# A change to a kernel

A Trainium2 kernel in raw Bass. Each change is traced through the code before it is run; then its result is given, and at the end why.

## The inputs

From the reference program:

~~~python
kernel_name = 'mk_xattn_ffn_d2_seqx_r4_f62a4c'
~~~

The reference program's inputs, by name, type and shape:

~~~text
x: float32 [8, 256, 256]
ctx_1024: float32 [8, 256, 256]
mask_BxSxS2_bf0: bool [8, 256, 256]
L0_xattn_Wq: float32 [256, 256]
L0_xattn_bq: float32 [256]
L0_xattn_Wk: float32 [256, 256]
L0_xattn_bk: float32 [256]
L0_xattn_Wv: float32 [256, 256]
L0_xattn_bv: float32 [256]
L0_xattn_Wo: float32 [256, 256]
L0_xattn_bo: float32 [256]
L0_xattn_rel_k_table: float32 [33, 16]
L0_xattn_rel_v_table: float32 [33, 16]
L0_ffn_W_router: float32 [256, 4]
L0_ffn_W1: float32 [4, 256, 1024]
L0_ffn_b1: float32 [4, 1024]
L0_ffn_Wo: float32 [1024, 256]
L0_ffn_bo: float32 [256]
L0_ffn_ln_gamma: float32 [256]
L0_ffn_ln_beta: float32 [256]
L1_xattn_Wq: float32 [256, 256]
L1_xattn_Wk: float32 [256, 256]
L1_xattn_Wv: float32 [256, 256]
L1_xattn_Wout: float32 [256, 256]
L1_xattn_b_out: float32 [256]
L1_ffn_weight: float32 [256, 256]
~~~

## The kernel

This version passes the check below. Parts that the changes do not touch are left out, as marked.

~~~python
from contextlib import ExitStack
import numpy as np
import concourse.bass as bass
from concourse import mybir
F32 = mybir.dt.float32
BF16 = mybir.dt.bfloat16
U8 = mybir.dt.uint8
ALU = mybir.AluOpType
ACT = mybir.ActivationFunctionType
AX = mybir.AxisListType
P = 128
B, S, D = 8, 256, 256
H = 16
DK = D // H
T = S // P
C = D // P
E, I = 4, 1024
IC = I // P
R = 16
NREL = 2 * R + 1
XLO = -(P + R)
XN = 2 * (P + R)
# ... lines 23 to 29 left out
STACK = len(QPART) * DK
PAIRS = 16
QPAIRS = PAIRS // T
SLOTS = PAIRS + T
INV_AFTER = QPAIRS + 3
INV_SLOT = [INV_AFTER + 1, SLOTS - 1]
# ... lines 36 to 57 left out
def attention_steps(thread):
    out = []
    for p in range(PAIRS):
        out.append(("S", p))
        if p == QPAIRS + 2 and thread == "A":
            out += [("W", p - 3)] + [("R", j) for j in range(4)] + [("T", p - 2)]
            continue
        out += [("T", p - 2)] if p >= 2 else []
        out += [("I", 0)] if p - 2 == INV_AFTER else []
# ... lines 67 to 114 stand in the diff
             Wr, W1, b1, Wf, bf, gamma, beta, Wq1, Wk1, Wv1, Wo1, bo1, Wb, out):
    with ExitStack() as stack:
        def sb(name, shape, dt=F32):
            return stack.enter_context(nc.sbuf_tensor(name, shape, dt))
        def dram(name, shape, dt=F32):
            return nc.dram_tensor(name, shape, dt, kind="Internal").ap()
# ... lines 121 to 130 left out
        rows = sb("rows", [P, 8, D])
        BV_D, BV_O0, BV_O1, BO0, BF_, GAMMA, BETA, BO1 = range(8)
        chb = sb("chb", [P, 6, C])
        relk_st = sb("relk_st", [STACK, 3, XN], BF16)
# ... lines 135 to 140 left out
        EC0 = 2 * R
# ... lines 142 to 144 left out
        CTT = sb("CTT", [P, C, S])
        XT = sb("XT", [P, C, S])
        XO = sb("XO", [P, T, D])
        QS = sb("QS", [STACK, H, S], BF16)
# ... lines 149 to 170 left out
        wt_mem = sb("wt_mem", [P, 4096])
# ... lines 172 to 183 left out
        mx = sb("mx", [P, 2 * PAIRS])
# ... lines 185 to 189 left out
        ohT = sb("ohT", [3 * E, S], BF16)
        hold = sb("hold", [P, 1])
        am = sb("am", [P, 3, T])
        wsum = sb("wsum", [P, 2])
        def split_room(mem, at):
# ... lines 195 to 201 stand in the diff
        def bank(n):
            return PS[:, n, :]
        def halves(n, a=C):
            return bank(n).rearrange("p (c s) -> p c s", c=a)
        scr = {"A": dict(q=dram("q_scr", (3, C, P, S), BF16), k=[dram(f"k_scr{v}", (3, C, P, S), BF16) for v in range(T)]),
               "B": dict(q=dram("qb_scr", (3, C, P, S), BF16), k=[dram("kb_scr", (3, C, P, S), BF16)])}
        rv_scr = dram("rv_scr", (T, H, DK, P))
        relv_small = dram("relv_small", (3, NREL, DK))
        relv_pad = dram("relv_pad", (3, XN, DK))
        sems = {("A", n): new_sem("a_" + n) for n in PER_A}
        sems.update({("B", n): new_sem("b_" + n) for n in PER_B})
        PER = {k: (PER_A if k[0] == "A" else PER_B)[k[1]] for k in sems}
        SHIFT = {"A": 0, "P": 1, "B": -1, "a": -1, "b": -2}
# ... lines 215 to 217 left out
        big_loaded, sync_passed = new_sem("big_loaded"), new_sem("sync_passed")
# ... lines 219 to 223 left out
        def sig(ins, thread, name, by=1):
            ins.then_inc(sems[sem_of(thread, name)], by)
            raised[sem_of(thread, name)] += by
        def waiter(eng, it, off, carrier=None):
            def wait(thread, *names, n=None):
                for name in names:
                    key = sem_of(thread, name)
                    per = PER[key]
                    value = (off + SHIFT[thread] + (1 if key[0] == "B" else 0)) * per + (per if n is None else n)
                    assert n is None or 0 < n <= per, (key, n)
                    if isinstance(it, int):
                        if 0 <= it + off + SHIFT[thread] < B:
                            eng.wait_ge(sems[key], it * per + value)
                    else:
                        assert value > 0, (key, value)
                        eng.wait_ge(sems[key], it * per + value)
                        if carrier is not None:
# ... lines 241 to 254 stand in the diff
        rkpad = et_mem[0:DK, 2048:2048 + 3 * XN].rearrange("p (a b) -> p a b", a=3)
        rkres = et_mem[0:DK, 2048 + 3 * XN:2048 + 6 * XN].rearrange("p (a b) -> p a b", a=3)
        rkP = [KS[0:DK, :, :, :].rearrange("p t h s -> p (t h s)")[:, i * 3 * XN:(i + 1) * 3 * XN].rearrange("p (a b) -> p a b", a=3) for i in range(3)]
        rv3 = Z[0:NREL, 0, 0:3 * DK].rearrange("p (a d) -> p a d", a=3)
        rvb = Z[0:NREL, 1, 0:2 * DK].rearrange("p (a d) -> p a d", a=2)
        rvrow = OT[:, 0, 0:2 * DK].rearrange("p (a d) -> p a d", a=2)
        b1v = [et_mem[0:E, i * I:(i + 1) * I] for i in range(2)]
        b1bf = [QS[0:E, 4 * i:4 * i + 4, :].rearrange("p h s -> p (h s)") for i in range(3)]
# ... lines 263 to 275 left out
        def _(sp):
            for m, w in enumerate([Wq0, Wk0, Wv0, Wo0, Wq1, Wk1, Wv1, Wo1]):
                sp.dma_start(WST[:, m, :, :], w.rearrange("(o p) d -> p o d", p=P)).then_inc(w_loaded, 16)
            sp.dma_start(wb, Wb.rearrange("(o p) d -> p o d", p=P)).then_inc(w_loaded, 16)
            sp.wait_ge(rel_step, 1)
            for a in range(3):
                sp.dma_start(relv_small[a], rv3[:, a, :]).then_inc(rel_dma, 16)
            sp.wait_ge(rel_dma, 48)
            low, mid = -R - XLO + 1, NREL - 2
            for a in range(3):
                sp.dma_start(relv_pad[a, 0:low, :], relv_small[a, 0:1, :].broadcast_to([low, DK])).then_inc(rel_dma, 16)
                sp.dma_start(relv_pad[a, low:low + mid, :], relv_small[a, 1:1 + mid, :]).then_inc(rel_dma, 16)
                sp.dma_start(relv_pad[a, low + mid:XN, :], relv_small[a, NREL - 1:NREL, :].broadcast_to([XN - low - mid, DK])).then_inc(rel_dma, 16)
            sp.wait_ge(rel_dma, 48 + 144)
            def toeplitz(a, first, n):
                return bass.AP(relv_pad.tensor, (a * XN + first) * DK, [[DK, P], [1, n * DK]])
            sp.dma_start(relv_d[:, :, :].rearrange("p s d -> p (s d)"), toeplitz(0, -(P - 1) - XLO, P + 1)).then_inc(relv_tab, 16)
            sp.dma_start(relv_o[:, 0, :, :].rearrange("p s d -> p (s d)"), toeplitz(1, 1 - XLO, R + 1)).then_inc(relv_tab, 16)
            sp.dma_start(relv_o[:, 1, :, :].rearrange("p s d -> p (s d)"), toeplitz(2, -(P + R - 1) - XLO, R + 1)).then_inc(relv_tab, 16)
            sp.wait_ge(relk_done, 1)
            for j, part in enumerate(KPART):
                sp.dma_start(relk_st[j * DK:(j + 1) * DK, :, :], rkP[part]).then_inc(relv_tab, 16)
# ... lines 298 to 308 stand in the diff
                    wait(thread, "part2", "part3", n=o + 1)
                    if o < 2 or thread == "B":
                        wait({"P": "A", "B": "b"}[thread], kind + "_stacked")
                    sig(sp.dma_start(dst.rearrange("i g p t -> p (i g) t"), room[2].rearrange("p i g t -> p (i g) t")), thread, done, 16)
# ... lines 313 to 319 stand in the diff
                        wait("A", "base")
                        sig(sp.dma_start(X[:, :, :], tiles(batch_of(x, "P"))), "P", "x_loaded", 16)
                    elif (thread, step) == ("P", "part3"):
                        kind, v = [("q", 0), ("k", 0), ("k", 1)][n]
                        write("P", kind, room_a[n], scr["A"]["k"][v] if kind == "k" else scr["A"]["q"], n, ("q_written", "k0_written", "k1_written")[n])
                    elif (thread, step) == ("P", "k_stack"):
                        for v in range(T):
                            wait("P", f"k{v}_written")
# ... lines 328 to 333 stand in the diff
                        wait("A", "relv_sbuf", n=qt + 1)
                        if qt == 0:
                            wait("a", "relv_loaded")
                        for j in range(4):
                            sig(sp.dma_start(rv_scr[qt].rearrange("h d q -> d h q")[:, :, j * 2 * R:(j + 1) * 2 * R],
                                             RV[2 * R * j:2 * R * j + DK, :, :]), "A", "relv_written", 16)
                    elif (thread, step) == ("A", "relv_load"):
                        wait("A", "relv_written")
                        wait("B", "xT_psum")
                        for qt in range(T):
                            sig(sp.dma_start(RVC[:, :, qt * P:(qt + 1) * P], rv_scr[qt].rearrange("(g h) d q -> (h d) g q", g=C)), "A", "relv_loaded", 16)
                    elif (thread, step) == ("B", "mask") and n == 0:
                        wait("b", "mask_scaled")
                        sig(sp.dma_start(MK[:, :, :], tiles(batch_of(mask, "B"))), "B", "mask_loaded", 16)
                    elif (thread, step) == ("B", "part3"):
                        write("B", "kq"[n], room_b[n], scr["B"]["k"][0] if n == 0 else scr["B"]["q"], n, "kq"[n] + "_written")
                    elif (thread, step) == ("B", "l1_stack"):
# ... lines 351 to 353 left out
                        else:
                            wait("B", "q_written")
# ... lines 356 to 358 left out
                        sig(sp.dma_start(tiles(batch_of(out, "B")), FB[:, :, :]), "B", "stored", 16)
            iterations(sp, body)
            sp.wait_ge(sems["B", "stored"], (1 + B) * 16)
        @block.gpsimd
        def _(pool):
# ... lines 364 to 382 left out
            pool.wait_ge(const_made, CONSTS)
            for n, times in PER_B.items():
# ... lines 385 to 392 stand in the diff
                    sig(G.tensor_tensor(m["rs"][:, :], m["ve"][:, :], halfs[:, :], ALU.pow), thread, "rstd")
                def carry():
# ... lines 395 to 401 stand in the diff
                        power("B", 1)
                    elif (thread, step) == ("A", "scale"):
                        wait("A", "relv_loaded", "wT_sbuf")
                        sig(G.tensor_tensor(RVC.rearrange("p g (t q) -> p g t q", t=T), RVC.rearrange("p g (t q) -> p g t q", t=T),
                                            RT[:, :, :, :].rearrange("p t g q -> p g t q"), ALU.mult), "A", "relv_scaled")
                    elif (thread, step) == ("P", "base"):
                        wait("P", "x_loaded")
                        wait("A", "x1_ready")
                        sig(add_row(XO, X, BO0), "P", "base")
                    elif (thread, step) == ("A", "copy"):
                        wait("B", "k_psum", "v_psum")
                        wait("A", "ctxT_sbuf")
                        carry()
                        sig(G.tensor_copy(CTB[:, :, :], CTT[:, :, :]), "A", "ctx_copied")
                    elif (thread, step) == ("B", "ffn_xT"):
                        wait("B", "xn_ready", n=1)
                        wait("b", "stored")
                        sig(add_row(FB, XNB, BF_), "B", "ffn_base")
                    elif (thread, step) == ("B", "ffn_end"):
                        wait("B", "x2_ready")
                        sig(add_row(FB, Z, BO1), "B", "base")
                    elif (thread, step) == ("B", "mask") and n == 1:
                        wait("B", "mask_loaded")
                        wait("b", "masked")
                        carry()
                        sig(G.tensor_scalar(MA[:, :, :], MK[:, :, :], MASKED, None, ALU.mult), "B", "mask_scaled")
                        wait("B", "mask_scaled")
                        carry()
                        for t in range(T):
                            sig(G.affine_select(out=MA[:, t, :], in_=MA[:, t, :], compare_op=ALU.is_ge, fill=MASKED,
                                                base=t * P, pattern=[[-1, S]], channel_multiplier=1), "B", "mask_ready")
            iterations(pool, body)
        @block.scalar
        def _(act):
# ... lines 436 to 438 left out
            for a, r in enumerate([0, NREL - 1]):
                act.dma_start(rvb[:, a, :], relv[r].partition_broadcast(NREL)).then_inc(aux_loaded, 16)
                act.dma_start(rvrow[:, a, :], relv[r].partition_broadcast(P)).then_inc(aux_loaded, 16)
                act.dma_start(chb[:, 2 + a, 0:1], bass.AP(relk.tensor, r * DK, [[0, P // DK], [1, DK], [1, 1]])).then_inc(aux_loaded, 16)
            act.dma_start(b1v[0], b1).then_inc(aux_loaded, 16)
            for a, b_ in enumerate([bq0, bk0]):
                act.dma_start(chb[:, a, :], b_.rearrange("(g p) -> p g", p=P), allow_slow_non_contiguous=True).then_inc(aux_loaded, 16)
            for row, src in [(BV_D, bv0), (BO0, bo0), (BF_, bf), (GAMMA, gamma), (BETA, beta), (BO1, bo1)]:
                act.dma_start(rows[:, row, :], src.partition_broadcast(P)).then_inc(aux_loaded, 16)
            act.dma_start(wr[:, :, :], Wr.rearrange("(c p) e -> p c e", p=P)).then_inc(aux_loaded, 16)
            for m in range(8):
# ... lines 450 to 458 stand in the diff
                        wait(thread, "f32_ready", n=o + 1)
                        sig(A.activation(part[:, 0, :, :], full, ACT.Copy), thread, "part1")
                    else:
                        wait(thread, "resid", n=o + 1)
                        sig(A.activation(part[:, 1, :, :], resid, ACT.Copy), thread, "part2")
                def exponentials(thread, p):
                    m = small[thread]
                    qt = p // QPAIRS
                    nk = S if thread == "A" or qt else P
# ... lines 468 to 473 left out
                    elif p == 0:
                        wait(other, "wT_psum")
                        wait("b", "rinv")
                    for i in range(2):
                        h = 2 * p + i
                        src = bank(p % 2)[:, i * S:i * S + nk] if thread == "A" else SM[:, p % 2, i, 0:nk]
# ... lines 480 to 486 stand in the diff
                        sig(A.activation(CTT[:, :, :], halves(6), ACT.Copy), "P", "ctxT_sbuf")
                    elif (thread, step) == ("P", "xT"):
                        wait("P", "xT_psum")
                        wait("A", "q_psum")
# ... lines 491 to 524 stand in the diff
                        qt = n // 4
                        wait("A", "relv_psum", n=qt + 1)
                        if qt == 0:
# ... lines 528 to 530 left out
                        sig(A.activation(RV[:, :, :], bank(RVB).rearrange("p (q h) -> p h q", h=H), ACT.Copy), "A", "relv_sbuf")
                    elif (thread, step) == ("B", "ffn_xT"):
# ... lines 533 to 544 left out
                    elif (thread, step) == ("B", "l1_f32"):
                        if n == 0:
                            wait("B", "k_psum", "ffn_psum")
# ... lines 548 to 554 left out
        def _(dve):
# ... lines 556 to 590 left out
            after(V.tensor_scalar(wscale[:, :], bank(4)[:, 0:1], 1.0 / (D * D), BIT_EPS, ALU.mult, ALU.add))
# ... lines 592 to 596 left out
            dve.wait_ge(abs_psum, 4)
            after(V.tensor_copy(wbT[:, :, :], bank(5)[:, 0:D].bitcast(BF16).rearrange("p (c d) -> p c d", c=C)))
# ... lines 599 to 607 stand in the diff
                        ins = V.bn_stats(m["st6"][:, t, :], src[:, t, :])
                    sig(ins, thread, "stats")
                    wait(thread, "stats", n=4 * n + 1)
# ... lines 611 to 613 left out
                    sig(ins, thread, "stats", 2)
                    wait(thread, "stats", n=4 * n + 3)
                    sig(V.tensor_scalar(m["ve"][:, :], m["mv"][:, :, 1], eps, None, ALU.add), thread, "stats")
                def normed(thread, n, src, dst):
# ... lines 618 to 622 left out
                def cut(thread, step, o):
                    full, resid, part = (room_a if thread == "P" else room_b)[o]
                    if step == "resid":
                        wait(thread, "part1", n=o + 1)
                        sig(V.tensor_tensor(resid, full, part[:, 0, :, :], ALU.subtract), thread, "resid")
                    else:
                        wait(thread, "part2", n=o + 1)
                        sig(V.tensor_tensor(part[:, 2, :, :], resid, part[:, 1, :, :], ALU.subtract), thread, "part3")
                def largest(thread, p):
                    nm = small[thread]["nm"]
                    wait(thread, "scores", n=p + 1)
# ... lines 634 to 653 left out
                    sig(V.tensor_scalar(nm[:, 2 * p:2 * p + 2], mx[:, 2 * p:2 * p + 2], -(DK ** -0.5), None, ALU.mult), "B", "negmax")
# ... lines 655 to 666 left out
                        sig(V.tensor_copy(WT_[:, 0:nk, 2 * hp:2 * hp + 2, :], src), "A", "wT_sbuf")
# ... lines 668 to 672 left out
                        sig(V.tensor_copy(WTB[:, p % 2, 0:nk, :, :], src), "B", "wT_sbuf")
                def inverse(thread, qt):
                    m = small[thread]
                    wait(thread, "exped", n=(qt + 1) * H)
# ... lines 677 to 681 left out
                    else:
                        wait(other, "wT_psum")
                    if thread == "A":
                        sig(V.reciprocal(rinv[:, :, :], m["sums"][:, qt, :].unsqueeze(2).broadcast_to([P, H, DK])), "A", "rinv")
                    else:
                        sig(V.reciprocal(m["sums"][:, qt, :], m["sums"][:, qt, :]), "B", "inverted")
                        wait("B", "inverted", n=qt + 1)
                        sig(V.scalar_tensor_tensor(out=rinv[:, :, :], in0=mx[:, qt * H:(qt + 1) * H].unsqueeze(2).broadcast_to([P, H, DK]), scalar=0.5 * MASKED,
                                                   in1=m["sums"][:, qt, :].unsqueeze(2).broadcast_to([P, H, DK]), op0=ALU.is_gt, op1=ALU.mult), "B", "rinv")
                    wait(thread, "wT_psum", n=INV_SLOT[qt] + 1)
                    sig(V.tensor_copy(RT[:, qt, :, :], bank(PW0 + INV_SLOT[qt] % 2)[:, 0:D].rearrange("p (g q) -> p g q", g=C)), thread, "wT_sbuf")
# ... lines 693 to 699 stand in the diff
                    elif (thread, step) == ("P", "normed"):
                        wait("P", "ctxT_psum")
                        normed("P", 0, X, CT)
                    elif (thread, step) == ("P", "v"):
                        wait("P", "v_psum")
                        wait("A", "pv_psum")
                        vp = bank(5).rearrange("p (k h a d) -> p k h a d", k=T, a=2, d=DK)
                        for a in range(2):
                            for var in range(2):
                                dst = V2[:, var, :, :, :].rearrange("p k (h a) d -> p k h a d", a=2)[:, :, :, a, a * DK:(a + 1) * DK]
                                first, last = (BV_D, BV_D) if var == 0 else (BV_O0, BV_O1)
                                row = rows[:, first:last + 1, :].rearrange("p k (h a d) -> p k h a d", a=2, d=DK)[:, :, :, a, :]
                                if var == 0:
                                    row = row.broadcast_to([P, T, H // 2, DK])
                                sig(V.tensor_tensor(dst, vp[:, :, :, a, :], row, ALU.add), "P", "v_sbuf")
                    elif step in ("resid", "part3"):
                        cut(thread, step, n)
                    elif step == "S" or step == "l1_S":
# ... lines 718 to 720 left out
                    elif step == "I" or step == "l1_I":
# ... lines 722 to 726 left out
                        sig(V.tensor_tensor(ot, po, rt, ALU.mult), "A", "unloaded")
                    elif (thread, step) == ("A", "finish"):
                        wait("A", "relv_scaled", "unloaded")
                        sig(V.tensor_tensor(OT[:, :, :], OT[:, :, :], RVC, ALU.add), "A", "oT")
# ... lines 731 to 733 left out
                        sig(V.tensor_tensor(Y[:, :, :], halves(RVB), XO[:, :, :], ALU.add), "A", "x1_ready")
# ... lines 735 to 746 left out
                        sig(V.tensor_reduce(lmax[:, :], lp, AX.X, ALU.max), "B", "route")
# ... lines 748 to 752 left out
                        sig(V.tensor_tensor(lg[:, :, :], lg[:, :, :], firsts[:, :, :], ALU.mult), "B", "route")
                        wait("B", "route", n=3)
                        sig(V.tensor_reduce(lmax[:, :], lg[:, :, :], AX.X, ALU.max), "B", "route")
# ... lines 756 to 760 left out
                    elif (thread, step) == ("B", "experts"):
                        if n == 0:
                            wait("B", "ohT_psum", n=1)
                            wait("b", "h_psum")
                            sig(V.tensor_copy(ohT[:, :], bank(6)[0:3 * E, 0:S // 2].bitcast(BF16)), "B", "ohT_sbuf")
                            wait("B", "xT_sbuf", n=1)
                            wait("b", "scores")
                        wait("B", "ohT_psum", n=2 + n)
                        for e in range(2):
                            sig(V.tensor_tensor(XE[:, 2 * n + e, :, :], XTB[:, :, :], bank(7 - n).rearrange("p (e s) -> p e s", e=2)[:, e:e + 1, :].broadcast_to([P, C, S]), ALU.mult), "B", "x_expert")
                    elif (thread, step) == ("B", "ffn_sum"):
                        wait("B", "ffn_psum", "ffn_base")
                        sig(V.tensor_tensor(XNB[:, :, :], halves(6), FB[:, :, :], ALU.add), "B", "ffn_sum")
                        wait("B", "ffn_sum")
# ... lines 775 to 778 left out
                        sig(V.tensor_tensor(XNB[:, :, :], XNB[:, :, :], rows[:, GAMMA:GAMMA + 1, :].broadcast_to([P, T, D]), ALU.mult), "B", "ffn_scale")
                        wait("B", "ffn_scale", n=1)
                        sig(V.tensor_tensor(XNB[:, :, :], XNB[:, :, :], rows[:, BETA:BETA + 1, :].broadcast_to([P, T, D]), ALU.add), "B", "ffn_scale")
                        wait("B", "ffn_scale", n=2)
                        sig(V.tensor_tensor(Z[:, :, :], Y[:, :, :], XNB[:, :, :], ALU.add), "B", "x2_ready")
# ... lines 784 to 790 left out
                            sig(V.tensor_copy(dst, vp[:, :, :, a, :]), "B", "v_sbuf")
                    elif (thread, step) == ("B", "l1_finish"):
                        wait("B", "weighed", "wT_sbuf")
                        wait(other, "y_psum")
                        sig(V.tensor_tensor(ot, po, rt, ALU.mult), "B", "oT")
                    elif (thread, step) == ("B", "l1_output"):
                        wait("B", "y_psum", "base")
                        sig(V.tensor_tensor(Z[:, :, :], halves(5), FB[:, :, :], ALU.add), "B", "x3_ready")
# ... lines 799 to 801 left out
                        sig(V.tensor_reduce(am[:, 0, :], XNB[:, :, :], AX.X, ALU.max, apply_absolute_value=True), "B", "amax")
                        wait("B", "amax", n=1)
                        sig(V.tensor_scalar(am[:, 0, :], am[:, 0, :], BIT_EPS, None, ALU.add), "B", "amax")
                        wait("B", "amax", n=2)
                        V.reciprocal(am[:, 1, :], am[:, 0, :])
                        sig(V.tensor_scalar(am[:, 2, :], am[:, 0, :], wscale[:, :], 1.0 / 127.0, ALU.mult, ALU.mult), "B", "amax")
# ... lines 808 to 812 left out
                        sig(V.tensor_scalar(XNB[:, :, :], XNB[:, :, :], 127.0, -128.0, ALU.min, ALU.max), "B", "zq")
                        wait("B", "zq", n=2)
                        sig(V.tensor_scalar(XNB[:, :, :], XNB[:, :, :], ROUND, None, ALU.add), "B", "zq")
                        wait("B", "zq", n=3)
                        sig(V.tensor_scalar(AQ, XNB[:, :, :], -ROUND, None, ALU.add), "B", "aq")
                    elif (thread, step) == ("B", "bit_T"):
                        wait("B", "aT_psum")
                        sig(V.tensor_copy(AQT, bank(5)[:, 0:D].bitcast(BF16).rearrange("p (c s) -> p c s", c=C)), "B", "aT_sbuf")
# ... lines 821 to 827 left out
        def _(pe):
            TE = nc.tensor
            pe.wait_ge(const_made, CONSTS)
            pe.wait_ge(w_loaded, 16 * 9)
            for m in range(8):
                if m >= 4:
                    pe.wait_ge(wtr_sbuf, m - 3)
                for c in range(C):
                    for o in range(C):
                        ins = TE.transpose(bank(m % 4)[:, c * D + o * P:c * D + (o + 1) * P], WST[:, m, o, c * P:(c + 1) * P], ident[:, :])
                ins.then_inc(wtr_psum, 1)
            pe.wait_ge(abs_psum, 1)
            TE.matmul(bank(4)[:, 0:1], ones, wsum[:, 0:1], start=True, stop=True).then_inc(abs_psum, 1)
            pe.wait_ge(abs_psum, 3)
            wbps = bank(5)[:, 0:D].bitcast(BF16)
            for c in range(C):
                for o in range(C):
# ... lines 845 to 853 stand in the diff
                            ins = TE.transpose(bank(dst_bank)[:, c * S + t * P:c * S + (t + 1) * P], src[:, t, c * P:(c + 1) * P], ident[:, :])
                    sig(ins, thread, name)
                def project_T(m, src, dst_bank, thread, name):
                    for g in range(C):
                        for c in range(C):
                            ins = TE.matmul(bank(dst_bank)[:, g * S:(g + 1) * S], wT[:, m, c, g * P:(g + 1) * P], src[:, c, :], start=c == 0, stop=c == C - 1)
                    sig(ins, thread, name)
# ... lines 861 to 865 left out
                def scores(thread, p):
# ... lines 867 to 872 left out
                    elif p == 0:
                        wait(thread, "q_stacked", "k_stacked")
                        if thread == "A":
                            wait("A", "rel_sbuf")
# ... lines 877 to 883 left out
                    for i in range(2):
# ... lines 885 to 891 left out
                        q0, k0 = (P - 2 * R, P) if qt == 0 else (0, P - R)
                        ins = TE.matmul(sv[q0:q0 + 2 * R, i, k0:k0 + R], EC[:, qt, h, :], ident[EC0:EC0 + R, EC0:EC0 + R], start=False, stop=True, skip_group_check=True)
                    sig(ins, thread, "scores")
                def probs_T(thread, p):
                    qt = p // QPAIRS
                    at = slot(p)
                    wait(thread, "exped", n=2 * (p + 1))
                    if at >= 2:
                        wait(thread, "wT_sbuf", n=at - 1)
# ... lines 901 to 903 left out
                    else:
                        wait(other, "wT_sbuf")
# ... lines 906 to 909 left out
                def weigh_values(thread, p):
# ... lines 911 to 922 left out
                    g, row = hp // 4, 32 * (hp % 4)
# ... lines 924 to 936 left out
                def relative_values(qt, j):
# ... lines 938 to 941 left out
                    for i in range(32):
# ... lines 943 to 947 left out
                        if seam:
                            s = (P - 1 if qt == 0 else R - 1) - q
                            ins = TE.matmul(ps, relv_o[:, qt, s:s + 2, :].rearrange("p s d -> p (s d)"), WT_[:, 1 - qt, :, q], start=False, stop=True, skip_group_check=True)
                    if j == 3:
                        sig(ins, "A", "relv_psum")
                def inverse_T(thread, qt):
                    at = INV_SLOT[qt]
                    wait(thread, "rinv", n=qt + 1)
                    wait(thread, "wT_sbuf", n=at - 1)
                    for g in range(C):
# ... lines 958 to 971 stand in the diff
                    elif (thread, step) == ("P", "xT"):
                        wait("P", "xn_ready", "ctxT_sbuf")
                        transpose_tiles(CT, 6, "P", "xT_psum")
                    elif (thread, step) == ("P", "q"):
                        wait("P", "xT_sbuf")
                        project_T(0, XT, 6, "P", "q_psum")
# ... lines 978 to 984 stand in the diff
                            wait("P", "rel_sbuf", n=n - 1)
# ... lines 986 to 992 stand in the diff
                        for t in range(T):
# ... lines 994 to 1000 stand in the diff
                    elif step == "T" or step == "l1_T":
                        probs_T(thread, n)
                    elif step == "W" or step == "l1_W":
                        weigh_values(thread, n)
                    elif step == "R":
                        relative_values(n // 4, n % 4)
                    elif step == "I" or step == "l1_I":
                        inverse_T(thread, n)
                    elif (thread, step) == ("A", "output"):
                        wait("A", "oT", "relv_sbuf")
                        project(3, OT, RVB, "A", "y_psum")
                    elif (thread, step) == ("B", "ffn_xT"):
                        wait("B", "xn_ready", n=1)
                        wait("b", "v_sbuf")
                        if with_a:
                            wait("A", "rel_sbuf")
                        transpose_tiles(XNB, 6, "B", "xT_psum")
# ... lines 1018 to 1036 left out
                    elif (thread, step) == ("B", "up"):
# ... lines 1038 to 1040 left out
                        elif n % 4 == 0 and n >= 8:
                            wait("B", "gelu", n=n // 4 - 1)
# ... lines 1043 to 1050 left out
                    elif (thread, step) == ("B", "down"):
                        wait("B", "gelu", n=max(3, n + 1))
# ... lines 1053 to 1057 left out
                    elif (thread, step) == ("B", "l1_k"):
                        wait("B", "gelu")
                        wait("a", "ctx_copied")
                        project_T(5, CTB, 7, "B", "k_psum")
                    elif (thread, step) == ("B", "l1_v"):
                        wait("B", "ffn_sum")
# ... lines 1064 to 1067 left out
                        transpose_tiles(XNB, 7, "B", "xT_psum")
# ... lines 1069 to 1098 left out
def kernel(**inputs):
# ... lines 1100 to 1103 left out
    for name in _INS:
        a = np.ascontiguousarray(inputs[name])
        arrays[f"in_{name}"] = a
        args.append(nc.dram_tensor(f"in_{name}", a.shape, mybir.dt.from_np(a.dtype), kind="ExternalInput").ap())
    args.append(nc.dram_tensor("out", (B, S, D), F32, kind="ExternalOutput").ap())
    _program(nc, *args)
    return run_bass_kernel_spmd(nc, [arrays], core_ids=[0]).results[0]["out"]
~~~

## The check

Each version is built for the chip and then run in the instruction-level simulator with its race detector on. The run must end, and the outputs must be finite and agree with the reference within bounds. A version can fail by a data race, a semaphore race, a deadlock, NaN or inf, wrong values, a read of memory that it has not written, or a refusal by the build. The simulator fills memory that was never written with NaN and refuses most reads of bytes that still belong to an earlier tile.

## Change 1, to the kernel above

~~~diff
--- before.py
+++ after.py
@@ -67,48 +67,45 @@
         out += [("W", p - 3)] if p >= 3 else []
     out += [("T", PAIRS - 2), ("W", PAIRS - 3), ("T", PAIRS - 1), ("W", PAIRS - 2), ("W", PAIRS - 1)]
     return out + ([("R", 4 + j) for j in range(4)] if thread == "A" else []) + [("I", 1)]
-FFN_START = {("S", 0): [("mask", 0), ("stats", 0), ("normed", 0)], ("S", 1): [("ffn_xT", 0)], ("S", 2): [("router", 0)],
-             ("T", 1): [("onehot_T", 0), ("experts", 0)], ("S", 4): [("experts", 1), ("mask", 1)]}
-BESIDE = [[("B", "up", n)] + ([("B", "gelu", n // 4 - 1)] if n % 4 == 0 and n else []) for n in range(2 * IC)]
+LAST = {("S", 0): [("stats", 3)], ("S", 1): [("normed", 3)], ("S", 2): [("quantise", 0)], ("S", 3): [("bit_T", 0)], ("T", 1): [("bit", 0)]}
+START = {("S", 0): [("mask", 0)], ("S", 2): [("stats", 0)], ("T", 0): [("normed", 0)], ("T", 1): [("ffn_xT", 0)]}
+HEAD = 7
+BESIDE = [[("B", "router", 0)], [("B", "onehot_T", 0), ("B", "experts", 0)], [("B", "experts", 1), ("B", "mask", 1)]]
+BESIDE += [[("B", "up", n)] + ([("B", "gelu", n // 4 - 1)] if n % 4 == 0 and n else []) for n in range(2 * IC)]
 BESIDE += [
     [("B", "down", 0), ("B", "gelu", 3)], [("B", "down", 1)], [("B", "down", 2)], [("B", "down", 3), ("B", "l1_k", 0)],
-    [("B", "ffn_sum", 0), ("B", "l1_v", 0)], [("B", "l1_f32", 0)], [("B", "ffn_end", 0), ("B", "part1", 0)], [("B", "resid", 0)],
-    [("B", "part2", 0), ("B", "stats", 2)], [("B", "part3", 0), ("B", "normed", 2)], [("A", "copy", 0)], [("B", "l1_stack", 0), ("B", "l1_xT", 0)],
-    [("P", "ctxT", 0), ("P", "stats", 0)], [("B", "l1_q", 0), ("P", "normed", 0)], [("B", "l1_f32", 1)], [("P", "xT", 0), ("B", "part1", 1)],
-    [("B", "resid", 1)], [("P", "q", 0), ("B", "part2", 1)], [("B", "part3", 1)], [("P", "f32", 0)], [("B", "l1_stack", 1), ("P", "k", 0)],
-    [("P", "part1", 0)], [("P", "resid", 0), ("P", "f32", 1)], [("P", "part2", 0)], [("P", "part1", 1), ("P", "part3", 0)], [("P", "resid", 1)],
-    [("P", "q_stack", 0), ("P", "part2", 1)], [("P", "part3", 1)]]
+    [("B", "ffn_sum", 0), ("B", "l1_v", 0)], [("B", "l1_f32", 0)], [("B", "ffn_end", 0), ("B", "part1", 0)], [("B", "resid", 0), ("A", "copy", 0)],
+    [("B", "part2", 0), ("B", "stats", 2)], [("P", "ctxT", 0), ("B", "part3", 0), ("B", "normed", 2)], [("P", "stats", 0)],
+    [("B", "l1_xT", 0), ("P", "normed", 0)], [("B", "l1_stack", 0)],
+    [("B", "l1_q", 0), ("P", "xT", 0)], [("B", "l1_f32", 1)], [("P", "q", 0), ("B", "part1", 1)], [("B", "resid", 1), ("P", "f32", 0)],
+    [("B", "part2", 1), ("P", "part1", 0)], [("P", "k", 0), ("P", "resid", 0), ("B", "part3", 1)], [("P", "part2", 0)], [("P", "part3", 0), ("B", "l1_stack", 1)],
+    [("P", "f32", 1)], [("P", "part1", 1)], [("P", "resid", 1), ("P", "q_stack", 0)], [("P", "part2", 1)], [("P", "part3", 1)]]
 LATER = [[("P", "part1", 2)], [("P", "resid", 2)], [("P", "part2", 2)], [("P", "part3", 2), ("P", "v", 0)], [("P", "k_stack", 0), ("P", "base", 0)]]
 RELATIVE = [("P", "rel", n) for n in range(9)]
-def order(with_a, with_b, with_prep):
-    there = {"A": with_a, "B": with_b, "P": with_prep}
-    out = [("P", "load", 0)]
-    groups, started, last = list(BESIDE), False, False
-    for step in attention_steps("A"):
+def order(k):
+    attention = attention_steps("A")
+    out, groups = [("P", "load", 0)], list(BESIDE)
+    for step in attention[HEAD:]:
         out.append(("A",) + step)
-        out += [("B",) + s for s in FFN_START.get(step, [])]
-        started = started or step == ("S", 4)
-        last = last or step == ("S", PAIRS - 1)
-        if started and groups and (last or groups[0] != [("P", "f32", 0)]):
+        if groups and (groups[0] != [("P", "f32", 1)] or attention.index(step) >= attention.index(("S", PAIRS - 1))):
             out += groups.pop(0)
     out += [s for group in groups for s in group]
     out += [("A", "unload", 0), ("A", "relv_load", 0), ("P", "f32", 2)] + RELATIVE[:2]
-    rest = LATER[:3] + [[s] for s in RELATIVE[2:5]] + LATER[3:] + [[s] for s in RELATIVE[5:]]
-    steps = [("B", "l1_" + s, n) for s, n in attention_steps("B")]
-    for step in steps:
-        out.append(step)
-        if step[1:] == ("l1_S", 2):
-            out.append(("A", "scale", 0))
-        elif step[1:] == ("l1_S", 4):
-            out.append(("A", "finish", 0))
-        elif step[1:] == ("l1_S", 5):
-            out.append(("A", "output", 0))
-        if step[1] == "l1_S" and step[2] > 0 and rest:
+    rest = LATER[:3] + [[s] for s in RELATIVE[2:4]] + LATER[3:] + [[s] for s in RELATIVE[4:6]]
+    for step in attention_steps("B"):
+        if step == ("I", 1):
+            out.append(RELATIVE[6])
+        out.append(("B", "l1_" + step[0], step[1]))
+        out += {("S", 2): [("A", "scale", 0)], ("S", 4): [("A", "finish", 0)], ("S", 5): [("A", "output", 0)]}.get(step, [])
+        if step[0] == "S" and step[1] > 0 and rest:
             out += rest.pop(0)
-    rest = [s for group in rest for s in group]
-    out += [("B", "l1_finish", 0), ("B", "l1_output", 0)]
-    out += [("B", s, n) for s, n in [("stats", 3), ("normed", 3), ("quantise", 0), ("bit_T", 0), ("bit", 0)]] + rest
-    return [s for s in out if there[s[0]]]
+    out += [RELATIVE[7], ("B", "l1_finish", 0), RELATIVE[8], ("B", "l1_output", 0)]
+    out = [(0,) + s for s in out]
+    for step in attention[:HEAD]:
+        out.append((1, "A") + step)
+        out += [(0, "B") + s for s in LAST.get(step, [])] + [(1, "B") + s for s in START.get(step, [])]
+    shift = {"A": 0, "P": 1, "B": -1}
+    return [s for s in out if 0 <= k + s[0] + shift[s[1]] < B]
 def slot(n_pair):
     return n_pair + (1 if n_pair > INV_AFTER else 0)
 def _program(nc, x, ctx_in, mask, Wq0, bq0, Wk0, bk0, Wv0, bv0, Wo0, bo0, relk, relv,
@@ -195,7 +192,7 @@
             return (mem[:, at:at + C * S].rearrange("p (c s) -> p c s", c=C), mem[:, at + C * S:at + 2 * C * S].rearrange("p (c s) -> p c s", c=C),
                     mem[:, at + 2 * C * S:at + 7 * C * S // 2].bitcast(BF16).rearrange("p (i c s) -> p i c s", i=3, c=C))
         et_mem = ET[:, :, :, :].rearrange("p t h q -> p (t h q)")
-        room_a = [split_room(et_mem, 0), split_room(et_mem, 7 * C * S // 2), split_room(wt_mem[:, :], 2048)]
+        room_a = [split_room(et_mem, 0), split_room(et_mem, H * P), split_room(wt_mem[:, :], 2048)]
         room_b = [split_room(q1_mem[:, :], 0)] * 2
         PS = stack.enter_context(nc.psum_tensor("PS", [P, 8, 512], F32))
         PW0, PO, RVB, FB0, FB1 = 2, 4, 5, 6, 7
@@ -241,14 +238,15 @@
                             eng.nop().then_inc(carrier, 1)
             return wait
         def iterations(eng, body, before_loop=None):
-            body(0, -1, order(False, False, True), False)
-            body(0, 0, order(True, False, True), True)
+            body(0, -1, order(-1))
+            body(0, 0, order(0))
             if before_loop:
                 before_loop()
             with eng.Fori(0, B - 2) as it:
-                body(it, 1, order(True, True, True), True)
-            body(0, B - 1, order(True, True, False), True)
-            body(0, B, order(False, True, False), False)
+                assert order(1) == order(B - 2)
+                body(it, 1, order(1))
+            body(0, B - 1, order(B - 1))
+            body(0, B, order(B))
         k1f = k1_mem[:, :]
         rk = k1f[0:DK, 0:NREL]
         rkd = k1f[0:DK, 64:64 + 3 * NREL].rearrange("p (a b) -> p a b", a=3)
@@ -298,11 +296,10 @@
             for i in range(3):
                 sp.dma_start(b1p[i * E:(i + 1) * E, :], b1bf[i]).then_inc(relv_tab, 16)
             sp.wait_ge(relv_tab, 16 * 12)
-            def body(it, off, steps, with_a):
-                wait = waiter(sp, it, off, sync_passed)
+            def body(it, first, steps):
                 def batch_of(t, thread):
-                    first = off + SHIFT[thread]
-                    return (t[first:B] if first else t)[bass.ds(it, 1)] if not isinstance(it, int) else t[first:first + 1]
+                    at = off + SHIFT[thread]
+                    return t[at:at + 1] if isinstance(it, int) else t[at:B][bass.ds(it, 1)]
                 def tiles(ap):
                     return ap.rearrange("o (t p) d -> p (o t) d", p=P)
                 def write(thread, kind, room, dst, o, done):
@@ -313,7 +310,9 @@
                 def stack_up(thread, kind, src, dst):
                     for j, part in enumerate(QPART if kind == "q" else KPART):
                         sig(sp.dma_start(dst[j * DK:(j + 1) * DK, :, :], src[part].rearrange("g (h d) t -> d (g h) t", d=DK)), thread, kind + "_stacked", 16)
-                for thread, step, n in steps:
+                for ahead, thread, step, n in steps:
+                    off = first + ahead
+                    wait = waiter(sp, it, off, sync_passed)
                     if (thread, step) == ("P", "load"):
                         wait("A", "xT_psum")
                         sig(sp.dma_start(CT[:, :, :], tiles(batch_of(ctx_in, "P"))), "P", "ctx_loaded", 16)
@@ -328,6 +327,7 @@
                             stack_up("P", "k", scr["A"]["k"][v], KS[:, v, :, :])
                     elif (thread, step) == ("P", "q_stack"):
                         wait("P", "q_written")
+                        wait("A", "scores")
                         stack_up("P", "q", scr["A"]["q"], QS[:, :, :])
                     elif (thread, step) == ("A", "R") and n % 4 == 3:
                         qt = n // 4
@@ -385,8 +385,7 @@
                 pool.nop().then_inc(sems["B", n], times)
             pool.nop().then_inc(batches_setup, 1)
             setup_over(pool)
-            def body(it, off, steps, with_a):
-                wait = waiter(pool, it, off)
+            def body(it, first, steps):
                 def power(thread, n):
                     m = small[thread]
                     wait(thread, "stats", n=4 * (n + 1))
@@ -395,7 +394,9 @@
                     G.tensor_tensor(hold[:, :], halfs[:, 0:1], halfs[:, 1:2], ALU.add)
                 def add_row(dst, src, row):
                     return G.tensor_tensor(dst[:, :, :], src[:, :, :], rows[:, row:row + 1, :].broadcast_to([P, T, D]), ALU.add)
-                for thread, step, n in steps:
+                for ahead, thread, step, n in steps:
+                    off = first + ahead
+                    wait = waiter(pool, it, off)
                     if step == "stats":
                         power(thread, n)
                     elif (thread, step) == ("B", "ffn_sum"):
@@ -450,9 +451,7 @@
                 act.wait_ge(wtr_psum, m + 1)
                 A.activation(wT[:, m, :, :], halves(m % 4), ACT.Copy).then_inc(wtr_sbuf, 1)
             setup_over(act)
-            def body(it, off, steps, with_a):
-                wait = waiter(act, it, off)
-                other = "A" if with_a else "b"
+            def body(it, first, steps):
                 def cut(thread, step, o):
                     full, resid, part = (room_a if thread == "P" else room_b)[o]
                     if step == "part1":
@@ -480,7 +479,11 @@
                         sig(A.activation(W[:, p % W_RING, i, 0:nk], src, ACT.Exp, bias=m["nm"][:, h:h + 1],
                                          scale=1.0 if thread == "A" else DK ** -0.5,
                                          accum_out=m["sums"][:, qt, h % H:h % H + 1]), thread, "exped")
-                for thread, step, n in steps:
+                for ahead, thread, step, n in steps:
+                    off = first + ahead
+                    wait = waiter(act, it, off)
+                    with_a = not isinstance(it, int) or 0 <= off < B
+                    other = "A" if with_a else "b"
                     if (thread, step) == ("P", "ctxT"):
                         wait("P", "ctxT_psum")
                         wait("A", "k_psum", "v_psum", "ctx_copied")
@@ -491,34 +494,37 @@
                         sig(A.activation(XT[:, :, :], halves(6), ACT.Copy), "P", "xT_sbuf")
                     elif (thread, step) == ("P", "f32") and n == 0:
                         wait("P", "q_psum")
-                        wait("A", "scores")
+                        wait("A", "scores", n=QPAIRS)
                         for g in range(C):
                             ins = A.activation(room_a[0][0][:, g, :], halves(6)[:, g, :], ACT.Identity, bias=chb[:, 0, g:g + 1])
                         sig(ins, "P", "f32_ready")
                     elif (thread, step) == ("P", "f32"):
                         v = n - 1
                         wait("P", "k_psum")
+                        wait("A", "scores")
                         if v == 1:
                             wait("A", "relv_psum", "pv_psum")
                         for g in range(C):
                             for kt in range(T):
                                 col = 1 if kt == v else (5 if kt > v else 4)
-                                ins = A.activation(room_a[n][0][:, g, kt * P:(kt + 1) * P], halves(6)[:, g, kt * P:(kt + 1) * P], ACT.Identity, bias=chb[:, col, g:g + 1])
+                                ins = A.activation(room_a[n][0][:, g, kt * P:(kt + 1) * P], halves(7)[:, g, kt * P:(kt + 1) * P], ACT.Identity, bias=chb[:, col, g:g + 1])
                         sig(ins, "P", "f32_ready")
                     elif step in ("part1", "part2"):
                         cut(thread, step, n)
                     elif (thread, step) == ("P", "rel"):
                         wait("P", "rel_psum", n=n + 1)
+                        if n % 4 == 0 and n < 8:
+                            wait("P", ("q_written", "k0_written")[n // 4])
                         if n == 0:
-                            wait("P", "q_written", "k0_written")
+                            wait("P", "part3", n=1)
                         if n < 8:
                             sig(A.activation(ET[:, n // 4, :, (n % 4) * 32:(n % 4 + 1) * 32],
-                                             bank(7 - n % 2).rearrange("p (q h) -> p h q", h=H), ACT.Copy), "P", "rel_sbuf")
+                                             bank(6 + n % 2).rearrange("p (q h) -> p h q", h=H), ACT.Copy), "P", "rel_sbuf")
                         else:
                             for t in range(T):
                                 at = R if t == 0 else 0
                                 sig(A.activation(EC[:, t, :, at:at + R],
-                                                 bank(7)[EC0:EC0 + R, t * 256:(t + 1) * 256].rearrange("p (q h) -> p h q", h=H), ACT.Copy), "P", "rel_sbuf")
+                                                 bank(6)[EC0:EC0 + R, t * 256:(t + 1) * 256].rearrange("p (q h) -> p h q", h=H), ACT.Copy), "P", "rel_sbuf")
                     elif (thread, step) == ("A", "S"):
                         exponentials("A", n)
                     elif (thread, step) == ("A", "R") and n % 4 == 3:
@@ -599,9 +605,7 @@
             dve.wait_ge(relv_tab, 16 * 12)
             dve.nop().then_inc(setup_dve, 1)
             setup_over(dve)
-            def body(it, off, steps, with_a):
-                wait = waiter(dve, it, off)
-                other = "A" if with_a else "b"
+            def body(it, first, steps):
                 def stats(thread, n, src, eps):
                     m = small[thread]
                     for t in range(T):
@@ -693,7 +697,11 @@
                 po = bank(PO).rearrange("p (t g q) -> p g t q", t=T, g=C)
                 ot = OT[:, :, :].rearrange("p g (t q) -> p g t q", t=T)
                 rt = RT[:, :, :, :].rearrange("p t g q -> p g t q")
-                for thread, step, n in steps:
+                for ahead, thread, step, n in steps:
+                    off = first + ahead
+                    wait = waiter(dve, it, off)
+                    with_a = not isinstance(it, int) or 0 <= off < B
+                    other = "A" if with_a else "b"
                     if (thread, step) == ("P", "stats"):
                         wait("P", "x_loaded")
                         stats("P", 0, X, LN_EPS)
@@ -845,9 +853,7 @@
                     ins = TE.transpose(wbps[:, c * D + o * P:c * D + (o + 1) * P], wbbf[:, o, c * P:(c + 1) * P], ident_bf[:, :])
             ins.then_inc(abs_psum, 1)
             setup_over(pe)
-            def body(it, off, steps, with_a):
-                wait = waiter(pe, it, off)
-                other = "A" if with_a else "b"
+            def body(it, first, steps):
                 def transpose_tiles(src, dst_bank, thread, name):
                     for c in range(C):
                         for t in range(T):
@@ -958,14 +964,19 @@
                         hs = H // C
                         ins = TE.transpose(bank(PW0 + at % 2)[:, g * P:(g + 1) * P], rinv[:, g * hs:(g + 1) * hs, :].rearrange("p h d -> p (h d)"), ident[:, :])
                     sig(ins, thread, "wT_psum")
-                for thread, step, n in steps:
+                for ahead, thread, step, n in steps:
+                    off = first + ahead
+                    wait = waiter(pe, it, off)
+                    with_a = not isinstance(it, int) or 0 <= off < B
+                    other = "A" if with_a else "b"
                     if (thread, step) == ("P", "ctxT"):
                         wait("P", "ctx_loaded")
                         wait("B", "v_sbuf")
                         transpose_tiles(CT, 6, "P", "ctxT_psum")
                     elif (thread, step) == ("P", "k"):
-                        wait("P", "f32_ready", n=1)
-                        project_T(1, CTT, 6, "P", "k_psum")
+                        wait("P", "ctxT_sbuf")
+                        wait("B", "f32_ready")
+                        project_T(1, CTT, 7, "P", "k_psum")
                     elif (thread, step) == ("P", "v"):
                         wait("A", "x1_ready")
                         project(2, CTT, 5, "P", "v_psum")
@@ -978,7 +989,7 @@
                     elif (thread, step) == ("P", "rel") and n < 8:
                         if n == 0:
                             wait("P", "q_stacked")
-                            wait("B", "f32_ready")
+                            wait("P", "f32_ready", n=1)
                         elif n == 1:
                             wait("P", "f32_ready")
                         else:
@@ -986,7 +997,7 @@
                         qt, q0 = n // 4, (n % 4) * 32
                         for q in range(q0, q0 + 32):
                             lo = -q - XLO
-                            ins = TE.matmul(bank(7 - n % 2)[:, (q - q0) * H:(q - q0 + 1) * H], relk_st[:, 0, lo:lo + P], QS[:, :, qt * P + q], start=q == q0, stop=True, skip_group_check=True)
+                            ins = TE.matmul(bank(6 + n % 2)[:, (q - q0) * H:(q - q0 + 1) * H], relk_st[:, 0, lo:lo + P], QS[:, :, qt * P + q], start=q == q0, stop=True, skip_group_check=True)
                         sig(ins, "P", "rel_psum")
                     elif (thread, step) == ("P", "rel"):
                         wait("P", "rel_sbuf", n=7)
@@ -994,7 +1005,7 @@
                             for j in range(R):
                                 q = (P - R + j) if t == 0 else (P + j)
                                 lo = ((P if t == 0 else P - R) - q) - XLO
-                                ins = TE.matmul(bank(7)[EC0:EC0 + R, t * 256 + j * H:t * 256 + (j + 1) * H], relk_st[:, 1 + t, lo:lo + R], QS[:, :, q], start=t == 0 and j == 0, stop=True, skip_group_check=True)
+                                ins = TE.matmul(bank(6)[EC0:EC0 + R, t * 256 + j * H:t * 256 + (j + 1) * H], relk_st[:, 1 + t, lo:lo + R], QS[:, :, q], start=t == 0 and j == 0, stop=True, skip_group_check=True)
                         sig(ins, "P", "rel_psum")
                     elif step == "S" or step == "l1_S":
                         scores(thread, n)
~~~

### Trace

1. The hunks in order.
- `order(k)` replaces `order(with_a, with_b, with_prep)`. The first `HEAD = 7` steps of A for batch k+1 move to the end of iteration k, tagged `ahead` 1, and are mixed with `LAST` (ahead 0) and `START` (ahead 1).
- `room_a[1]` starts at `H * P`.
- `iterations` passes `(it, first, steps)`.
- In all five engines `off = first + ahead` and `wait` are rebuilt per step; `with_a` and `other` too on act, dve and pe.
- sp: `batch_of` uses `at`; `q_stack` gains `wait("A", "scores")`.
- act: waits in `f32` and `rel` change, k is read from bank 7, and the rel banks become `6 + n % 2`.
- pe: `k` goes to bank 7 with new waits; rel uses banks 6 and 7; the last rel uses bank 6.

2. Does the filter give each engine every step once? The list keeps a step when `0 <= k + s[0] + shift[s[1]] < B`.
- k = -1: P for batch 0 and the A head for batch 0 (-1+1+0 = 0).
- k = 0: A tail 0, P 1, A head 1, `START` of B 0.
- k = 1 to 6: everything; at k = 6 the largest are P 7 and A head 7, so `assert order(1) == order(B - 2)` holds.
- k = 7: A tail 7, B 6, `START` of B 7.
- k = 8: the rest of B 7.

No batch is lost or repeated.

3. Head steps. `attention_steps("A")` begins S0, S1, S2, T0, S3, T1, W0, which is seven entries, and every key in `LAST` and `START` is among them. The final `S` is index 45 of 58. The `("P", "f32", 1)` group has index 40, so it falls at step 47, after S15. `("P", "f32", 0)` is group 35 at step 42, long after S7, so `wait("A", "scores", n=QPAIRS)` on act waits for something already issued on pe.

4. Do the new rooms collide with ET? Room 0 holds columns 0 to 1791, and room 1 holds 2048 to 3839. ET's first half is columns 0 to 2047 and the second starts at 2048 (16 × 128). The rel copies n = 0..3 write the first half after `q_written`; n = 4..7 write the second after `k0_written`. Each of those DMAs follows `wait(thread, "part2", "part3", n=o + 1)`, so the reads of full and resid are also finished. `f32` 0 overwrites only the first half, after eight score pairs (qt 0); `f32` 1 waits for all scores. This closes.

5. Rel banks. n = 0 writes bank 6 after `wait("P", "f32_ready", n=1)`, the reader of q there. n = 1 writes bank 7 after all of `f32_ready`, the readers of k there. Later n wait for `rel_sbuf` n-1, which covers the reader of the same bank two steps earlier. The last one writes bank 6 after `rel_sbuf` 7, the copy of n = 6. P `k` into bank 7 waits for both `f32_ready` of B. PSUM access must be guarded by bank, as the Trainium skill's PSUM page states, and these waits do so.

6. Is B's bit tail safe beside the next `START`? On dve the order is quantise 3 steps, then `stats` 0, then `normed` 0, then `bit` at T1. XNB is last read by the `AQ` instruction, before `normed` 0 on the same engine; a wait between the two would be in left-out lines. `FB` is rewritten by pool only after `wait("b", "stored")`. The bank of the `bit` product and the memory of `AQ` are in left-out lines, so nothing is concluded there.

7. `off = first + ahead` is evaluated at every step, so `first` must survive the whole loop. Is it rebound in any body? On sp the old local `first` in `batch_of` was renamed `at`. On dve the unchanged `("P", "v")` branch, which is in the step loop of `body` itself, contains:
`first, last = (BV_D, BV_D) if var == 0 else (BV_O0, BV_O1)`
This rebinds the parameter `first` of `def body(it, first, steps)`. From `BV_D, BV_O0, BV_O1, ... = range(8)`, BV_O0 is 1. The loops end with var = 1, so `first` is 1 after every P `v` step.

8. Consequences by call:
- Loop call: `first` was 1 and stays 1; harmless.
- k = 7 and k = 8: no P steps, so `first` stays 7 and 8.
- k = 0: `first` goes from 0 to 1, so later steps of that list use an offset one too high.
- k = -1: `first` goes from -1 to 1, so later steps use an offset two too high.

9. Which dve steps follow `v` in k = -1? The list is P load, the P groups, rel, and LATER[3] with `v`, then the rest of P, then `(1, "A", "S", 0)` and the other head steps. For A S0, dve should use off = -1 + 1 = 0; it uses off = 1 + 1 = 2. The dve branch `step == "S"` has its body left out, but `largest` is the dve routine for scores and begins `wait(thread, "scores", n=p + 1)`. In `waiter`, `it` is the int 0, SHIFT["A"] is 0, and 0 <= 2 < 8, so the wait is emitted. Its value is 2 × per + 1 instead of 1.

10. Can that value be reached? `scores` is signalled once per pair, 16 per batch, so dve waits for 33. Dve is the engine that produces the negated maxima (`nm`), which act's exponentials read as bias, `bias=m["nm"][:, h:h + 1]`. With dve held at S0, no exponentials of pair 0 can proceed. Pair 2 reuses bank 0 through `bank(p % 2)`, and T0 on pe waits `wait(thread, "exped", n=2 * (p + 1))`. So pe issues at most S0 to S2 and then stops at T0. The semaphore can reach about 3, never 33. Act and pool then stall on signals from dve, and sp on one from act.

11. Does something stop the build first? The int path of `wait` asserts only `0 < n <= per`, and n = 1 passes. `sig` counts by name and does not use `off`, so totals of increments are unchanged. Nothing printed rejects the wrong value at build. Before S0 of A, the only dve steps are P steps in k = -1 up to `v`, with correct offsets; the race check has nothing new there beyond steps 4 and 5.

12. Weighing. The rebinding of `first` in dve's P `v` branch is certain on every schedule and bites in the very first list, before any output is made. The unseen bit bank is only possible and would be met much later. The forecast is a hang, with dve waiting for A's scores of a batch that cannot start.

Verdict before the run: it deadlocks (chance of passing: 4 in 100).

### Result

The version deadlocked.

~~~text
DeadlockException: Deadlock detected!
simulate(): machine quiescent with 56 timeline(s) still parked — deadlock:
  core 0 I-127: parked on SemWait { wait: SyncWait { sync_type: semaphore, id: 135, ant_name: Some("a_relv_sbuf"), wait_mode: sem_ge_imm, wait_value: Some(1), wait_reg: None }, receive_overhead_ns: 0 }
  core 0 I-1590: parked on SemWait { wait: SyncWait { sync_type: semaphore, id: 127, ant_name: Some("a_scores"), wait_mode: sem_ge_imm, wait_value: Some(33), wait_reg: None }, receive_overhead_ns: 7 }
  core 0 I-3382: parked on SemWait { wait: SyncWait { sync_type: semaphore, id: 129, ant_name: Some("a_exped"), wait_mode: sem_ge_imm, wait_value: Some(2), wait_reg: None }, receive_overhead_ns: 29 }
[cut]
~~~

## Trying a fix

Steps 7 to 10 found this fault. The vector engine's `first, last` line in `("P", "v")` leaves `first` at 1, so A's S0 of batch 0 waits at offset 2: 2 × 16 + 1 = 33, the `a_scores` value on I-1590. The `a_exped` wait for 2 on I-3382 is pe's T0 behind it.

~~~diff
--- before.py
+++ after.py
@@ -716,6 +716,6 @@
                             for var in range(2):
                                 dst = V2[:, var, :, :, :].rearrange("p k (h a) d -> p k h a d", a=2)[:, :, :, a, a * DK:(a + 1) * DK]
-                                first, last = (BV_D, BV_D) if var == 0 else (BV_O0, BV_O1)
-                                row = rows[:, first:last + 1, :].rearrange("p k (h a d) -> p k h a d", a=2, d=DK)[:, :, :, a, :]
+                                row0, row1 = (BV_D, BV_D) if var == 0 else (BV_O0, BV_O1)
+                                row = rows[:, row0:row1 + 1, :].rearrange("p k (h a d) -> p k h a d", a=2, d=DK)[:, :, :, a, :]
                                 if var == 0:
                                     row = row.broadcast_to([P, T, H // 2, DK])
~~~

With the two local names changed, `first` keeps the value passed to `body`, and the wait for A's S0 becomes 1, which pe's first score pair supplies. The same rows are added. No count, buffer or instruction order changes. The remaining risk is a second fault that the early hang hid: the new bank waits, the bit tail of B beside the next `START`, or left-out lines that rebind `first`. The printed waits close, so passing is more likely than not. Chance of passing: 77 in 100.

The patched version passed the check.

The pass confirms the rebinding as the cause of the deadlock; the patched version was not run on a chip. The patch cures it and gives up nothing: it edits no wait, buffer or order. The try's "No count" holds for the increments only: the targets of the waits after `v` do change, from the wrong offset to the one that the change meant, as 33 to 1 shows. No other printed line of the step loops rebinds `first`. That `a_exped` 2 "is pe's T0" rests partly on left-out lines: `scores` may wait for it at S2, before T0, to reuse bank 0.

## Why change 1 failed

The rule is Python's own, and comes from the code: a parameter is a local name, and an assignment in any branch of the body changes what later steps read. A wait's target is computed from that value while the program is built, so here one wrong offset becomes a fixed, unreachable count.

Before the change the parameter was `off`, so the same assignment did no harm.

A chip would hang too (not run): the wait value is in the program, and the Trainium skill's page on hangs names unsatisfiable semaphore waits as a cause.

The trace in hindsight. The forecast of the trace was right, and step 7 decided it. Step 9 relied on the left-out `S` branch and step 10 on left-out lines of `exponentials` and `scores`; the parked waits bear out that scores and exponentials are held, though whether TensorE stopped at S2 or T0 stays open. Step 6's "XNB is last read by the `AQ` instruction" rests partly on left-out lines. The deadlock settles nothing about steps 4 to 6, which it never reaches in full; the pass of the patched version shows that the checker objects to nothing there.

To carry over. When a change makes a function parameter be read anew on every trip of a step loop, search the whole body, unchanged branches included, for assignments to that name, and recompute the first wait after one.
